# A change to a kernel

A Trainium2 kernel in Tile for eight cores. Each change is traced through the code before it is run; then its result is given, and at the end why.

## The inputs

From the reference program:

~~~python
kernel_name = 'mk_flamingo_gated_d1_seqx_r8_91030b'
~~~

The reference program's inputs, by name, type and shape, before any split over the cores:

~~~text
x: bfloat16 [16, 256, 128]
ctx_512: bfloat16 [16, 1601, 64]
g_xattn: bfloat16 [1]
g_ffn: bfloat16 [1]
L0_xattn_Wk: bfloat16 [128, 128]
L0_xattn_bk: bfloat16 [128]
L0_xattn_Wq: bfloat16 [128, 128]
L0_xattn_bq: bfloat16 [128]
L0_xattn_Wv: bfloat16 [128, 128]
L0_xattn_bv: bfloat16 [128]
L0_xattn_Wck: bfloat16 [64, 128]
L0_xattn_bck: bfloat16 [128]
L0_xattn_Wcq: bfloat16 [128, 128]
L0_xattn_bcq: bfloat16 [128]
L0_xattn_Wcv: bfloat16 [64, 128]
L0_xattn_bcv: bfloat16 [128]
L0_xattn_Wp: bfloat16 [128, 128]
L0_xattn_bp: bfloat16 [128]
L0_ffn_rw1: bfloat16 [128, 512]
L0_ffn_rb1: bfloat16 [512]
L0_ffn_rw2: bfloat16 [512, 8]
L0_ffn_rb2: bfloat16 [8]
L0_ffn_w1: bfloat16 [8, 128, 512]
L0_ffn_b1: bfloat16 [8, 512]
L0_ffn_w2: bfloat16 [8, 512, 128]
L0_ffn_b2: bfloat16 [8, 128]
~~~

## The kernel

This version passes the check below.

~~~python
import contextlib
from collections import deque
import concourse.bass as bass
import concourse.tile as tile
from concourse import mybir
BF = mybir.dt.bfloat16
F32 = mybir.dt.float32
I32 = mybir.dt.int32
ALU = mybir.AluOpType
ACT = mybir.ActivationFunctionType
AX = mybir.AxisListType
PSUM = bass.MemoryType.PSUM
MESH = ("core_a", "core_b", "hbm")
H, D, C, T = 16, 8, 128, 256
NB = 2
UB = 12
LAG = 2
SC = 1.0 / (8.0 ** 0.5)
def input_shard_spec():
    return {"x": (MESH, None, None), "ctx_512": (MESH, None, None)}
def kernel(tc, ins, outs):
    nc = tc.nc
    out = outs[0]
    V, S, G, PE, SP = nc.vector, nc.scalar, nc.gpsimd, nc.tensor, nc.sync
    with contextlib.ExitStack() as st:
        cp = st.enter_context(tc.tile_pool(name="const", bufs=1))
        wk = st.enter_context(tc.tile_pool(name="work", bufs=2))
        pp = st.enter_context(tc.tile_pool(name="probs", bufs=8))
        hp = st.enter_context(tc.tile_pool(name="hp", bufs=6))
        pa = st.enter_context(tc.tile_pool(name="pa", bufs=1, space=PSUM))
        banks = {nm: pa.tile([128, 512], F32, name=nm) for nm in ("acc", "bg")}
        slots = {"acc": (3, 144), "bg": (1, 512)}
        ps_stack = contextlib.ExitStack()
        ps = ps_stack.enter_context(tc.tile_pool(name="ps", bufs=2, space=PSUM))
        def sc_tile(name):
            return ps.tile([128, UB, 128], F32, name=name, tag="sc")
        def carve(bank, shape, dt, slot=0):
            w = slots[bank][1]
            lo = slot * w
            cols = 1
            for d in shape[1:]:
                cols *= d
            ap = banks[bank][0:shape[0], lo:lo + w]
            if dt != F32:
                ap = ap.bitcast(dt)
            ap = ap[:, 0:cols]
            if len(shape) == 3:
                ap = ap.rearrange("p (a b) -> p a b", b=shape[2])
            elif len(shape) == 4:
                ap = ap.rearrange("p (a b c) -> p a b c", b=shape[2], c=shape[3])
            return ap
        def bg_tile(shape, dt, name):
            return carve("bg", shape, dt)
        def acc_tile(shape, dt, slot):
            return carve("acc", shape, dt, slot)
        x_sb = cp.tile([128, 4, C], BF, name="x_sb")
        x_v = ins["x"][:].rearrange("b s c -> (b s) c").rearrange("(t p) c -> p t c", p=128)
        ctx = [cp.tile([128, 13, 64], BF, name=f"ctx{b}") for b in range(NB)]
        Wckv = cp.tile([128, 2, 256], BF, name="Wckv")
        def load_ctx(b, eng):
            eng.dma_start(out=ctx[b][:, 0:12, :], in_=ins["ctx_512"][b, 0:1536, :].rearrange("(p k) c -> p k c", k=12))
        def load_ctx_tail(b, eng):
            eng.dma_start(out=ctx[b][0:65, 12, :], in_=ins["ctx_512"][b, 1536:1601, :])
        def load_w(nm, eng, rows=128, cols=128):
            t = cp.tile([rows, cols], BF, name="w_" + nm)
            eng.dma_start(out=t[:], in_=ins[nm][:, :])
            return t
        def load_col(nm, eng):
            t = cp.tile([128, 1], BF, name="c_" + nm)
            eng.dma_start(out=t[:], in_=ins[nm][:].unsqueeze(1))
            return t
        SP.dma_start(out=x_sb[:, 0, :], in_=x_v[:, 0, :])
        load_ctx(0, SP)
        warm = cp.tile([128, 1], F32, name="warm")
        V.memset(warm[:], 0.0)
        S.activation(out=warm[:], in_=warm[:], func=ACT.Exp)
        for hf in range(2):
            S.dma_start(out=Wckv[64 * hf:64 * hf + 64, hf, 0:128], in_=ins["L0_xattn_Wck"][:, :])
            V.memset(Wckv[64 - 64 * hf:128 - 64 * hf, hf, :], 0.0)
        Wcq = load_w("L0_xattn_Wcq", SP)
        bck = load_col("L0_xattn_bck", SP)
        bcq = load_col("L0_xattn_bcq", SP)
        load_ctx_tail(0, SP)
        for hf in range(2):
            SP.dma_start(out=Wckv[64 * hf:64 * hf + 64, hf, 128:256], in_=ins["L0_xattn_Wcv"][:, :])
        SP.dma_start(out=x_sb[:, 1:4, :], in_=x_v[:, 1:4, :])
        Wq = load_w("L0_xattn_Wq", SP)
        bq = load_col("L0_xattn_bq", SP)
        Wk = load_w("L0_xattn_Wk", SP)
        bk = load_col("L0_xattn_bk", SP)
        Wv = load_w("L0_xattn_Wv", SP)
        load_ctx(1, SP)
        load_ctx_tail(1, SP)
        Wp = load_w("L0_xattn_Wp", SP)
        bv = load_col("L0_xattn_bv", SP)
        bcv = load_col("L0_xattn_bcv", SP)
        g2 = cp.tile([128, 2], BF, name="g2")
        SP.dma_start(out=g2[:, 0:1], in_=ins["g_xattn"][:].unsqueeze(0).broadcast_to([128, 1]))
        SP.dma_start(out=g2[:, 1:2], in_=ins["g_ffn"][:].unsqueeze(0).broadcast_to([128, 1]))
        bp = cp.tile([1, 128], BF, name="bp")
        SP.dma_start(out=bp[:], in_=ins["L0_xattn_bp"][:].unsqueeze(0))
        rb2 = cp.tile([1, 8], BF, name="rb2")
        SP.dma_start(out=rb2[:], in_=ins["L0_ffn_rb2"][:].unsqueeze(0))
        b2 = cp.tile([8, 128], BF, name="b2")
        SP.dma_start(out=b2[:], in_=ins["L0_ffn_b2"][:, :])
        w1raw = cp.tile([128, 9, 512], BF, name="w1raw")
        w127 = cp.tile([128, 9, 512], BF, name="w127")
        SP.dma_start(out=w1raw[:, 8, :], in_=ins["L0_ffn_rw1"][:, :])
        SP.dma_start(out=w127[:, 8, :], in_=ins["L0_ffn_rw1"][127:128, :].broadcast_to([128, 512]))
        SP.dma_start(out=w1raw[:, 0:8, :], in_=ins["L0_ffn_w1"][:].rearrange("e c h -> c e h"))
        SP.dma_start(out=w127[:, 0:8, :], in_=ins["L0_ffn_w1"][:].rearrange("e c h -> c e h")[127:128].broadcast_to([128, 8, 512]))
        w2 = cp.tile([128, 8, 4, C], BF, name="w2")
        for e in range(8):
            SP.dma_start(out=w2[:, e], in_=ins["L0_ffn_w2"][e].rearrange("(k p) c -> p k c", p=128))
        rw2 = cp.tile([128, 4, 8], BF, name="rw2")
        SP.dma_start(out=rw2[:], in_=ins["L0_ffn_rw2"][:].rearrange("(k p) e -> p k e", p=128))
        hmask = cp.tile([128, H], F32, name="hmask")
        G.memset(hmask[:], 1.0)
        G.affine_select(out=hmask[:], in_=hmask[:], pattern=[[-8, H]], compare_op=ALU.is_ge, fill=0.0, base=0, channel_multiplier=1)
        G.affine_select(out=hmask[:], in_=hmask[:], pattern=[[8, H]], compare_op=ALU.is_ge, fill=0.0, base=7, channel_multiplier=-1)
        hm = cp.tile([128, H, 128], BF, name="hm")
        for h0 in range(0, H, 8):
            S.copy(out=hm[:, h0:h0 + 8, :], in_=hmask[:, h0:h0 + 8].unsqueeze(2).broadcast_to([128, 8, 128]))
        ident = cp.tile([128, 128], BF, name="ident")
        V.memset(ident[:], 1.0)
        G.affine_select(out=ident[:], in_=ident[:], pattern=[[-1, 128]], compare_op=ALU.is_equal, fill=0.0, base=0, channel_multiplier=1)
        zer = cp.tile([128, 512], BF, name="zer")
        V.memset(zer[:], 0.0)
        ones1 = cp.tile([1, 128], BF, name="ones1")
        G.memset(ones1[:], 1.0)
        twos1 = cp.tile([1, 128], BF, name="twos1")
        G.memset(twos1[:], 2.0)
        v9c = [cp.tile([128, 12, H, 9], BF, name=f"v9c{b}") for b in range(NB)]
        v9s = cp.tile([128, 4, H, 9], BF, name="v9s")
        v9t = [cp.tile([128, 8, 2, 9], BF, name=f"v9t{b}") for b in range(NB)]
        v9l = [cp.tile([16, H, 9], BF, name=f"v9l{b}") for b in range(NB)]
        G.memset(v9c[0][:, :, :, 8:9], 1.0)
        for b in range(NB):
            G.memset(v9t[b][:], 0.0)
            for u in range(2):
                G.memset(v9t[b][64 * u:64 * u + 64, :, u, 8:9], 1.0)
        G.memset(v9s[:, :, :, 8:9], 1.0)
        G.memset(v9c[1][:, :, :, 8:9], 1.0)
        def ln_parts(src, dst, n, tagp):
            mv = cp.tile([128, n, 2], F32, name=tagp + "mv")
            var = cp.tile([128, n], F32, name=tagp + "var")
            y = cp.tile([128, n], F32, name=tagp + "y")
            tmp = cp.tile([128, n], F32, name=tagp + "tmp")
            sts = cp.tile([128, n, 6], F32, name=tagp + "st")
            def stats():
                for t in range(n):
                    V.bn_stats(out=sts[:, t, :], in_=src(t))
                for t in range(n):
                    V.bn_aggr(out=mv[:, t, :], in_=sts[:, t, :])
            def guess():
                V.tensor_scalar(out=var[:], in0=mv[:, :, 1], scalar1=1e-5, scalar2=None, op0=ALU.add)
                V.tensor_scalar(out=y[:].bitcast(I32), in0=var[:].bitcast(I32), scalar1=1, scalar2=None, op0=ALU.logical_shift_right)
                V.tensor_scalar(out=y[:].bitcast(I32), in0=y[:].bitcast(I32), scalar1=-1, scalar2=0x5F3759DF, op0=ALU.mult, op1=ALU.add)
            def newton():
                V.tensor_mul(out=tmp[:], in0=y[:], in1=y[:])
                V.scalar_tensor_tensor(out=tmp[:], in0=tmp[:], scalar=-0.5, in1=var[:], op0=ALU.mult, op1=ALU.mult)
                V.scalar_tensor_tensor(out=y[:], in0=tmp[:], scalar=1.5, in1=y[:], op0=ALU.add, op1=ALU.mult)
            def norm():
                for t in range(n):
                    V.tensor_scalar(out=dst(t), in0=src(t), scalar1=mv[:, t, 0:1], scalar2=y[:, t:t + 1], op0=ALU.subtract, op1=ALU.mult)
            return [stats, lambda: [guess(), newton()], newton, norm]
        def layer_norm(src, dst, n, tagp):
            for f in ln_parts(src, dst, n, tagp):
                f()
        xn = cp.tile([128, 4, C], BF, name="xn")
        xT = cp.tile([128, 512], BF, name="xT")
        bias_f = {}
        def fcol(nm, col):
            t = cp.tile([128, 1], F32, name="f_" + nm)
            V.tensor_copy(out=t[:], in_=col[:])
            bias_f[nm] = t
        kT = cp.tile([128, 512], BF, name="kT")
        qT = cp.tile([128, 512], BF, name="qT")
        cqT = cp.tile([128, 512], BF, name="cqT")
        cqbd = [cp.tile([128, H, 128], BF, name=f"cqbd{t}") for t in range(4)]
        qbd = [cp.tile([128, H, 128], BF, name=f"qbd{t}") for t in range(4)]
        def transpose_x(t0, n):
            p = bg_tile([128, n * 128], BF, "ptx")
            for t in range(t0, t0 + n):
                PE.transpose(out=p[:, (t - t0) * 128:(t - t0 + 1) * 128], in_=xn[:, t, :], identity=ident[:])
            V.tensor_copy(out=xT[:, t0 * 128:(t0 + n) * 128], in_=p)
        def proj(W, bias, dst, lo, n):
            p = bg_tile([128, 512], F32, "pproj")
            PE.matmul(p[:, 0:n], W[:], xT[:, lo:lo + n], start=True, stop=True)
            V.tensor_scalar(out=dst[:, lo:lo + n], in0=p[:, 0:n], scalar1=bias_f[bias][:], scalar2=None, op0=ALU.add)
        def blockdiag(dst, src, t, h0, n):
            V.tensor_tensor(out=dst[t][:, h0:h0 + n, :], in0=src[:, t * 128:(t + 1) * 128].unsqueeze(1).broadcast_to([128, n, 128]), in1=hm[:, h0:h0 + n, :], op=ALU.mult)
        def vproj():
            p = bg_tile([128, 4, 128], F32, "pv")
            for t in range(4):
                PE.matmul(p[:, t, :], xT[:, t * 128:(t + 1) * 128], Wv[:], start=True, stop=True)
            V.tensor_copy(out=v9s[:, :, :, 0:8], in_=p.rearrange("p t (h d) -> p t h d", d=8))
        cT = [cp.tile([128, 7, 128], BF, name=f"cT{b}") for b in range(NB)]
        ckT = [cp.tile([128, 1601], BF, name=f"ckT{b}") for b in range(NB)]
        klbd = [cp.tile([128, H], BF, name=f"klbd{b}") for b in range(NB)]
        Pm = [cp.tile([16, 256], BF, name=f"Pm{b}") for b in range(NB)]
        def copy(eng, out, in_):
            if eng is S:
                S.copy(out=out, in_=in_)
            else:
                eng.tensor_copy(out=out, in_=in_)
        def ctx_tr(b, pt, eng):
            for m in range(6):
                PE.transpose(out=pt[:, m, :], in_=ctx[b][:, 2 * m:2 * m + 2, :].rearrange("p k c -> p (k c)"), identity=ident[:])
            if b:
                PE.transpose(out=pt[0:64, 6, 0:65], in_=ctx[b][0:65, 12, :], identity=ident[0:65, 0:65])
            copy(eng, cT[b][:, 0:6, :], pt[:, 0:6, :])
            if b:
                copy(eng, cT[b][0:64, 6, 0:65], pt[0:64, 6, 0:65])
        def ctx_k(b, lo, hi, p, eng):
            a = lo
            while a < hi:
                hf, m = divmod(a, 6)
                w = min(4, hi - a, 6 - m)
                PE.matmul(p[:, (a - lo) * 128:(a - lo + w) * 128], Wckv[:, hf, 0:128], cT[b][:, m:m + w, :], start=True, stop=True)
                a += w
            o = ckT[b][:, lo * 128:hi * 128]
            if eng is S:
                S.activation(out=o, in_=p[:, 0:(hi - lo) * 128], func=ACT.Identity, bias=bias_f["bck"][:])
            else:
                V.tensor_scalar(out=o, in0=p[:, 0:(hi - lo) * 128], scalar1=bias_f["bck"][:], scalar2=None, op0=ALU.add)
        def ctx_v(b, j0):
            p = bg_tile([128, 4, 128], F32, "pcv")
            for j in range(j0, j0 + 4):
                hf, m = divmod(j, 6)
                PE.matmul(p[:, j - j0, :], cT[b][:, m, :], Wckv[:, hf, 128:256], start=True, stop=True)
            V.tensor_copy(out=v9c[b][:, j0:j0 + 4, :, 0:8], in_=p.rearrange("p j (h d) -> p j h d", d=8))
        def ctx_tr_tail(b):
            pt = bg_tile([128, 128], BF, "ptt")
            PE.transpose(out=pt[0:64, 0:65], in_=ctx[b][0:65, 12, :], identity=ident[0:65, 0:65])
            V.tensor_copy(out=cT[b][0:64, 6, 0:65], in_=pt[0:64, 0:65])
        def ctx_tail(b):
            cl = wk.tile([64, 16], BF, name="cl", tag="cl")
            V.tensor_copy(out=cl[:], in_=cT[b][0:64, 6, 64:65].broadcast_to([64, 16]))
            p = bg_tile([128, 512], F32, "ptail")
            PE.matmul(p[:, 0:65], Wckv[0:64, 0, 0:128], cT[b][0:64, 6, 0:65], start=True, stop=True)
            for hf in range(2):
                PE.matmul(p[64 * hf:64 * hf + 64, 128:256], cT[b][0:64, 6, 0:64], Wckv[0:64, 0, 128:256], start=True, stop=True)
            PE.matmul(p[0:16, 256:384], cl[:], Wckv[0:64, 0, 128:256], start=True, stop=True)
            V.tensor_scalar(out=ckT[b][:, 1536:1601], in0=p[:, 0:65], scalar1=bias_f["bck"][:], scalar2=None, op0=ALU.add)
            for u in range(2):
                V.tensor_copy(out=v9t[b][64 * u:64 * u + 64, :, u, 0:8], in_=p[64 * u:64 * u + 64, 128 + 64 * u:192 + 64 * u].rearrange("p (h d) -> p h d", d=8))
            V.tensor_tensor(out=v9l[b][:, :, 0:8], in0=p[0:16, 256:384].rearrange("p (h d) -> p h d", d=8), in1=ident[0:16, 0:16].unsqueeze(2).broadcast_to([16, H, 8]), op=ALU.mult)
            V.tensor_copy(out=v9l[b][:, :, 8], in_=ident[0:16, 0:16])
            klf = wk.tile([128, 1], F32, name="klf", tag="klf")
            V.tensor_copy(out=klf[:], in_=ckT[b][:, 1600:1601])
            V.tensor_scalar(out=klbd[b][:], in0=hmask[:], scalar1=klf[:], scalar2=None, op0=ALU.mult)
        def mini(b):
            p = bg_tile([16, 256], F32, "pmini")
            PE.matmul(p[:], klbd[b][:], cqT[:, b * T:(b + 1) * T], start=True, stop=True)
            S.activation(out=Pm[b][:], in_=p[:], func=ACT.Exp, scale=SC)
        tg = cp.tile([128, 2], F32, name="tg")
        def gates():
            S.activation(out=tg[:], in_=g2[:], func=ACT.Tanh)
            V.tensor_scalar(out=htf[:], in0=tg[:, 1:2], scalar1=0.5, scalar2=None, op0=ALU.mult)
        w1p = cp.tile([128, 9, 512], BF, name="w1p")
        def prep_w1():
            for e in (8, 0, 1, 2, 3, 4, 5, 6, 7):
                G.tensor_sub(out=w1p[:, e, :], in0=w1raw[:, e, :], in1=w127[:, e, :])
            SP.dma_start(out=w1p[127:128, 8, :], in_=ins["L0_ffn_rb1"][:].unsqueeze(0))
            SP.dma_start(out=w1p[127:128, 0:8, :], in_=ins["L0_ffn_b1"][:, :].unsqueeze(0))
        crow = cp.tile([1, 128], BF, name="crow")
        def prep_crow():
            bs = cp.tile([128, 1], BF, name="bs")
            V.tensor_add(out=bs[:], in0=bv[:], in1=bcv[:])
            p = bg_tile([1, 128], F32, "pcr")
            PE.matmul(p[:], bs[:], Wp[:], start=True, stop=True)
            V.tensor_add(out=crow[:], in0=p[:], in1=bp[:])
        x2 = cp.tile([128, 4, C], F32, name="x2")
        xn2 = cp.tile([128, 4, C], BF, name="xn2")
        x2T = [cp.tile([128, 128], BF, name=f"x2T{t}") for t in range(4)]
        ysc = {}
        def normalise(t, kind, acc):
            rec = wk.tile([128, H], F32, name="rec", tag="rec")
            V.reciprocal(out=rec[:], in_=acc[:, :, 8])
            y = wk.tile([128, H, 8], F32, name="y" + kind, tag="y" + kind)
            V.tensor_mul(out=y[:], in0=acc[:, :, 0:8], in1=rec[:].unsqueeze(2).broadcast_to([128, H, 8]))
            ysc[t, kind] = y
            if t < 3:
                V.memset(acc, 0.0)
        def chain(t):
            st_ = {}
            def a():
                y = wk.tile([128, C], BF, name="yb", tag="yb")
                V.tensor_add(out=y[:], in0=ysc[t, "c"][:].rearrange("p h d -> p (h d)"), in1=ysc[t, "s"][:].rearrange("p h d -> p (h d)"))
                st_["y"] = y
            def b():
                pt = bg_tile([128, 128], BF, "pty")
                PE.transpose(out=pt, in_=st_["y"][:], identity=ident[:])
                yT = wk.tile([128, 128], BF, name="yT", tag="yT")
                V.tensor_copy(out=yT[:], in_=pt)
                st_["yT"] = yT
            def c():
                po = bg_tile([128, 128], F32, "po")
                PE.matmul(po, st_["yT"][:], Wp[:], start=True, stop=False)
                PE.matmul(po, ones1[:], crow[:], start=False, stop=True)
                V.scalar_tensor_tensor(out=x2[:, t, :], in0=po, scalar=tg[:, 0:1], in1=x_sb[:, t, :], op0=ALU.mult, op1=ALU.add)
                layer_norm(lambda _: x2[:, t, :], lambda _: xn2[:, t, :], 1, f"ln2{t}")
                V.memset(xn2[:, t, 127:128], 1.0)
            def d():
                p2 = bg_tile([128, 128], BF, "pt2")
                PE.transpose(out=p2, in_=xn2[:, t, :], identity=ident[:])
                V.tensor_copy(out=x2T[t][:], in_=p2)
            return [a, b, c, d]
        out_sb = cp.tile([128, 4, C], BF, name="out_sb")
        oacc = cp.tile([128, 4, C], F32, name="oacc")
        we = cp.tile([128, 4, 8], F32, name="we")
        htf = cp.tile([128, 1], F32, name="htf")
        def router(t, h, half):
            r = {}
            def a():
                pl = bg_tile([128, 8], F32, "pl")
                for k in range(4):
                    PE.matmul(pl, h()[:, k, :], rw2[:, k, :], start=(k == 0), stop=False)
                PE.matmul(pl, ones1[:] if half == 1.0 else twos1[:], rb2[:], start=False, stop=True)
                lg = wk.tile([128, 8], F32, name="lg", tag="lg")
                V.tensor_copy(out=lg[:], in_=pl)
                mx = wk.tile([128, 8], F32, name="mx", tag="mx")
                V.max(out=mx[:], in_=lg[:])
                dd = wk.tile([128, 1], F32, name="dd", tag="dd")
                V.tensor_sub(out=dd[:], in0=mx[:, 0:1], in1=mx[:, 1:2])
                r.update(lg=lg, mx=mx, dd=dd)
            def b():
                th = wk.tile([128, 1], F32, name="th", tag="th")
                S.activation(out=th[:], in_=r["dd"][:], func=ACT.Tanh, scale=0.5 * half)
                thf = wk.tile([128, 1], F32, name="thf", tag="thf")
                V.tensor_scalar(out=thf[:], in0=th[:], scalar1=tg[:, 1:2], scalar2=None, op0=ALU.mult)
                p2f = wk.tile([128, 1], F32, name="p2f", tag="p2f")
                V.tensor_scalar(out=p2f[:], in0=thf[:], scalar1=-0.5, scalar2=htf[:], op0=ALU.mult, op1=ALU.add)
                wa = wk.tile([128, 8], F32, name="wa", tag="wa")
                wb = wk.tile([128, 8], F32, name="wb", tag="wb")
                V.tensor_scalar(out=wa[:], in0=r["lg"][:], scalar1=r["mx"][:, 1:2], scalar2=p2f[:], op0=ALU.is_ge, op1=ALU.mult)
                V.tensor_scalar(out=wb[:], in0=r["lg"][:], scalar1=r["mx"][:, 0:1], scalar2=thf[:], op0=ALU.is_ge, op1=ALU.mult)
                web = wk.tile([128, 8], BF, name="web", tag="web")
                V.tensor_add(out=web[:], in0=wa[:], in1=wb[:])
                V.tensor_add(out=we[:, t, :], in0=wa[:], in1=wb[:])
                r["web"] = web
            def c():
                pw = bg_tile([8, 128], BF, "pw")
                PE.transpose(out=pw, in_=r["web"][:], identity=ident[:])
                weT = wk.tile([8, 128], BF, name="weT", tag="weT")
                V.tensor_copy(out=weT[:], in_=pw)
                r["weT"] = weT
            def d():
                pq = bg_tile([128, 128], F32, "pq")
                PE.matmul(pq, r["weT"][:], b2[:], start=True, stop=True)
                V.tensor_add(out=oacc[:, t, :], in0=pq, in1=x2[:, t, :])
            return [a, b, c, d]
        def router_early(t):
            r = {}
            def hidden():
                p = bg_tile([128, 4, 128], F32, "phe")
                for k in range(4):
                    PE.matmul(p[:, k, :], w1p[:, 8, k * 128:(k + 1) * 128], x2T[t][:], start=True, stop=True)
                r["p"] = p
                mid["v"] = True
            def act():
                r["h"] = hp.tile([128, 4, 128], BF, name="hse", tag="hse", bufs=2)
                th = hp.tile([128, 4, 128], BF, name="tht", tag="tht", bufs=2)
                S.activation(out=th[:], in_=r["p"], func=ACT.Tanh, scale=0.5)
                V.scalar_tensor_tensor(out=r["h"][:], in0=th[:], scalar=1.0, in1=r["p"], op0=ALU.add, op1=ALU.mult)
                mid["v"] = False
            ra, rb, rc, rd = router(t, lambda: r["h"], 0.5)
            return [[(hidden, 1), (act, "pre"), (ra, 1), (rb, "pre"), (rc, 1), (rd, 1)]]
        out_v = out[:].rearrange("b s c -> (b s) c").rearrange("(r t p) c -> p r t c", r=8, p=128)
        def gather(t0, n):
            every = cp.tile([128, 8, n * C], BF, name=f"every{t0}")
            with tc.collective(replica_groups=[list(range(8))], shared_outs=[every[:]], sems=1) as cc:
                (recv,) = cc.sems
                cc.remote_dma_broadcast_einops(every[:], out_sb[:, t0:t0 + n, :].rearrange("p t c -> p (t c)"), remote_sem=recv, repeat="R p f -> S p R f")
                cc.wait_inc(recv, 16, acquire=[every[:]])
            for t in range(n):
                SP.dma_start(out=out_v[:, :, t0 + t, :], in_=every[:, :, t * C:(t + 1) * C])
        bgq = deque()
        cur = deque()
        side = deque()
        done = set()
        clock = {"side": 0}
        mid = {"v": False}
        def add(fn, *args, label=None, w=1):
            bgq.append([(fn, args, label, w)])
        def add_group(fns):
            bgq.append([(f, (), None, w) for f, w in fns])
        def peek():
            if not cur and bgq:
                cur.extend(bgq.popleft())
            return cur[0][3] if cur else None
        def step():
            if peek() is None:
                return 1
            fn, args, label, w = cur.popleft()
            fn(*args)
            if label:
                done.add(label)
            return w
        def pump_pre():
            if peek() == "pre":
                step()
                return True
            return False
        def pump():
            clock["side"] += 1
            if side and clock["side"] >= 2 and not mid["v"]:
                clock["side"] = 0
                f = side.popleft()
                if f:
                    f()
                    return
            for _ in range(2):
                if peek() == "pre" or step():
                    break
        def flush():
            while cur or bgq or side:
                if side and not mid["v"]:
                    f = side.popleft()
                    if f:
                        f()
                step()
        def need(label):
            while label not in done:
                step()
        def keep_warm(n, src):
            for _ in range(n):
                PE.matmul(banks["acc"][:], zer[:, 0:128], src, start=True, stop=True, skip_group_check=True)
        ms = contextlib.ExitStack()
        ms.enter_context(tc.manual_schedule(engines={mybir.EngineType.PE, mybir.EngineType.Activation, mybir.EngineType.DVE}))
        keep_warm(8, zer[:])
        layer_norm(lambda _: x_sb[:, 0, :], lambda _: xn[:, 0, :], 1, "ln1a")
        ctx_tr(0, ps.tile([128, 6, 128], BF, name="pt0", tag="sc"), S)
        keep_warm(2, ctx[0][:, 0:8, :])
        fcol("bck", bck)
        transpose_x(0, 1)
        keep_warm(2, ctx[0][:, 0:8, :])
        ctx_k(0, 0, 6, ps.tile([128, 768], F32, name="pk0", tag="sc"), S)
        fcol("bcq", bcq)
        proj(Wcq, "bcq", cqT, 0, 128)
        keep_warm(2, cT[0][:, 0:4, :])
        for h0 in range(0, 16, 4):
            blockdiag(cqbd, cqT, 0, h0, 4)
        def bgk():
            return bg_tile([128, 512], F32, "pkh")
        lp = ln_parts(lambda t: x_sb[:, 1 + t, :], lambda t: xn[:, 1 + t, :], 3, "ln1b")
        add(ctx_v, 0, 0, label="cv0_0")
        add(lp[0], w=0)
        add(lambda: ctx_k(0, 6, 10, bgk(), V), label="ck0_6")
        add(lp[1], w=0)
        add(ctx_v, 0, 4, label="cv0_4")
        add(lp[2], w=0)
        add(lambda: ctx_k(0, 10, 12, bgk(), V), label="ck0_10")
        add(lp[3], w=0)
        add(ctx_v, 0, 8, label="cv0_8")
        add(ctx_tr_tail, 0)
        add(transpose_x, 1, 3)
        add(ctx_tail, 0)
        add(proj, Wcq, "bcq", cqT, 128, 384, label="tail0")
        add(lambda: [fcol("bq", bq), fcol("bk", bk)], w=0)
        add(proj, Wk, "bk", kT, 0, 512)
        add(proj, Wq, "bq", qT, 0, 512)
        add(vproj)
        add(mini, 0, label="mini0")
        for h0 in range(0, 16, 8):
            add(blockdiag, qbd, qT, 0, h0, 8, label="self0" if h0 else None, w=0)
        for h0 in range(0, 16, 8):
            add(blockdiag, qbd, qT, 1, h0, 8, label="self1" if h0 else None, w=0)
        for h0 in range(0, 16, 8):
            add(blockdiag, cqbd, cqT, 1, h0, 8, label="cross1" if h0 else None, w=0)
        add(gates, w=0)
        add(prep_crow, label="crow")
        add(lambda: ctx_tr(1, bg_tile([128, 7, 128], BF, "ptb"), V))
        add(lambda: ctx_k(1, 0, 4, bgk(), V))
        add(ctx_v, 1, 0)
        add(lambda: ctx_k(1, 4, 8, bgk(), V))
        add(ctx_v, 1, 4)
        add(lambda: ctx_k(1, 8, 12, bgk(), V))
        add(ctx_v, 1, 8)
        add(ctx_tail, 1, label="tail1")
        add(mini, 1, label="mini1")
        for t in (2, 3):
            for nm, dst, src in (("self", qbd, qT), ("cross", cqbd, cqT)):
                for h0 in range(0, 16, 8):
                    add(blockdiag, dst, src, t, h0, 8, label=f"{nm}{t}" if h0 else None, w=0)
        add(prep_w1, w=0)
        done.add("cross0")
        blocks = []
        for t in range(4):
            sl = ([(t, "s0", 0, h) for h in range(H)] if t % 2 else []) + [(t, "sd", 0, h) for h in range(H)]
            cl = [(t, "c", j, h) for j in range(12) for h in range(H)] + [(t, "x", 0, h) for h in range(8)]
            blocks += cl + sl if t == 0 else sl + cl
        left = {}
        for t, kind, j, h in blocks:
            k = (t, "s" if kind[0] == "s" else "c")
            left[k] = left.get(k, 0) + 1
        accs = {}
        def get_acc(t, k):
            if (t, k) not in accs:
                acc = acc_tile([128, H, 9], F32, 0 if k == "c" else (1 if t else 2))
                accs[t, k] = acc
            return accs[t, k]
        def scores(unit):
            s = sc_tile("s")
            i = 0
            while i < len(unit):
                t, kind, j, h = unit[i]
                b = t // 2
                n = 1
                while i + n < len(unit) and (i + n) % 4 and unit[i + n] == (t, kind, j, h + n):
                    n += 1
                if kind == "c":
                    need(f"cross{t}")
                    if b == 0 and j >= 6:
                        need("ck0_6" if j < 10 else "ck0_10")
                    PE.matmul(s[:, i:i + n, :], ckT[b][:, j * 128:j * 128 + 128], cqbd[t][:, h:h + n, :], start=True, stop=True)
                elif kind == "x":
                    need(f"tail{b}")
                    for u in range(2):
                        PE.matmul(s[64 * u:64 * u + 64, i:i + n, :], ckT[b][:, 1536:1600], cqbd[t][:, 8 * u + h:8 * u + h + n, :], start=True, stop=True)
                else:
                    need(f"self{t}")
                    k0 = b * T if kind == "s0" else t * 128
                    PE.matmul(s[:, i:i + n, :], kT[:, k0:k0 + 128], qbd[t][:, h:h + n, :], start=True, stop=True)
                i += n
            return s
        def mask(unit, P):
            i = 0
            while i < len(unit):
                n = 1
                if unit[i][1] == "sd":
                    while i + n < len(unit) and unit[i + n][1] == "sd":
                        n += 1
                    G.affine_select(out=P[:, i:i + n, :], in_=P[:, i:i + n, :], pattern=[[0, n], [1, 128]], compare_op=ALU.is_ge, fill=0.0, base=0, channel_multiplier=-1)
                i += n
        def pvs(unit, P):
            ended = []
            for i, (t, kind, j, h) in enumerate(unit):
                b = t // 2
                k = "s" if kind[0] == "s" else "c"
                acc = get_acc(t, k)
                if kind == "c":
                    if b == 0:
                        need(f"cv0_{j // 4 * 4}")
                    PE.matmul(acc[:, h, :], P[:, i, :], v9c[b][:, j, h, :], start=False, stop=False, skip_group_check=True)
                elif kind == "x":
                    if h == 0:
                        need(f"mini{b}")
                        PE.matmul(acc.rearrange("p h d -> p (h d)"), Pm[b][:, (t % 2) * 128:(t % 2) * 128 + 128], v9l[b][:].rearrange("p h d -> p (h d)"), start=False, stop=False, skip_group_check=True)
                    PE.matmul(acc.rearrange("p (u h) d -> p u h d", u=2)[:, :, h, :], P[:, i, :], v9t[b][:, h], start=False, stop=False, skip_group_check=True)
                else:
                    kt = 2 * b if kind == "s0" else t
                    PE.matmul(acc[:, h, :], P[:, i, :], v9s[:, kt, h, :], start=False, stop=False, skip_group_check=True)
                left[t, k] -= 1
                if left[t, k] == 0:
                    ended.append((t, k, acc))
            for t, k, acc in ended:
                normalise(t, k, acc)
                if left[t, "c"] == 0 and left[t, "s"] == 0 and t < 3:
                    cs = chain(t)
                    side.extend(cs[0:3] + [None] + cs[3:])
                    side.append(lambda t=t: [add_group(g) for g in router_early(t)])
        units = [blocks[i:i + UB] for i in range(0, len(blocks), UB)]
        pend = deque()
        for ui, unit in enumerate(units):
            s = scores(unit)
            n = len(unit)
            P = pp.tile([128, UB, 128], BF, name="P", tag="P")
            pre = pump_pre()
            S.activation(out=P[:, 0:n, :], in_=s[:, 0:n, :], func=ACT.Exp, scale=SC)
            mask(unit, P)
            pend.append((unit, P))
            if len(pend) > (5 if ui < 8 else LAG):
                pvs(*pend.popleft())
                if len(pend) > LAG:
                    pvs(*pend.popleft())
            if not pre:
                pump()
        while pend:
            pvs(*pend.popleft())
        flush()
        ps_stack.close()
        fh = st.enter_context(tc.tile_pool(name="fh", bufs=2, space=PSUM))
        fo = st.enter_context(tc.tile_pool(name="fo", bufs=2, space=PSUM))
        hid = {}
        pbank = {}
        seq = [(t, e) for t in range(3) for e in range(8)] + [(3, 8)] + [(3, e) for e in range(8)]
        steps = chain(3)
        r3 = router(3, lambda: hid[3, 8], 1.0)
        at = {0: [steps[0]], 1: [steps[1]], 2: [steps[2]], 6: [steps[3]], 13: [r3[0]], 14: [r3[1]], 15: [r3[2]], 16: [r3[3]]}
        def expert_out(t, e):
            if e % 4 == 0:
                pbank[t] = fo.tile([128, 4, C], F32, name="poe", tag="poe")
            po = pbank[t][:, e % 4, :]
            for k in range(4):
                PE.matmul(po, hid[t, e][:, k, :], w2[:, e, k, :], start=(k == 0), stop=(k == 3))
            if e % 4 == 3:
                for ee in range(e - 3, e + 1):
                    dst = oacc if ee < 7 else out_sb
                    V.scalar_tensor_tensor(out=dst[:, t, :], in0=pbank[t][:, ee % 4, :], scalar=we[:, t, ee:ee + 1], in1=oacc[:, t, :], op0=ALU.mult, op1=ALU.add)
        outq = deque()
        pairs = [seq[i:i + 2] for i in range(0, len(seq), 2)]
        n = len(pairs)
        for i in range(n + 2):
            if i < n:
                items = pairs[i]
                p = fh.tile([128, 8, 128], F32, name="ph", tag="ph")
                for a, (t, e) in enumerate(items):
                    for k in range(4):
                        PE.matmul(p[:, 4 * a + k, :], w1p[:, e, k * 128:(k + 1) * 128], x2T[t][:], start=True, stop=True)
                h = hp.tile([128, 8, 128], BF, name="hT", tag="hT")
                m = 4 * len(items)
                S.activation(out=h[:, 0:m, :], in_=p[:, 0:m, :], func=ACT.Silu)
                for a, (t, e) in enumerate(items):
                    hid[t, e] = h[:, 4 * a:4 * a + 4, :]
                outq.append(items)
            for f in at.get(i, []):
                f()
            if i >= 2:
                for t, e in outq.popleft():
                    if e < 8:
                        expert_out(t, e)
                        if e == 7 and t:
                            gather(*{1: (0, 2), 2: (2, 1), 3: (3, 1)}[t])
        ms.close()
~~~

## The check

Each version is built for the chip and then run in the instruction-level simulator with its race detector on. The run must end, and the outputs must be finite and agree with the reference within bounds. A version can fail by a data race, a semaphore race, a deadlock, NaN or inf, wrong values, a read of memory that it has not written, or a refusal by the build. The simulator fills memory that was never written with NaN and refuses most reads of bytes that still belong to an earlier tile. Tile gives a tile its slot at its first write; tiles of one tag take their slots in the order in which the code first writes them, while other ready work may be reordered; a deadlock over slots is found when the kernel is built.

## Change 1, to the kernel above

~~~diff
--- before.py
+++ after.py
@@ -257,7 +257,6 @@
         tg = cp.tile([128, 2], F32, name="tg")
         def gates():
             S.activation(out=tg[:], in_=g2[:], func=ACT.Tanh)
-            V.tensor_scalar(out=htf[:], in0=tg[:, 1:2], scalar1=0.5, scalar2=None, op0=ALU.mult)
         w1p = cp.tile([128, 9, 512], BF, name="w1p")
         def prep_w1():
             for e in (8, 0, 1, 2, 3, 4, 5, 6, 7):
@@ -265,9 +264,11 @@
             SP.dma_start(out=w1p[127:128, 8, :], in_=ins["L0_ffn_rb1"][:].unsqueeze(0))
             SP.dma_start(out=w1p[127:128, 0:8, :], in_=ins["L0_ffn_b1"][:, :].unsqueeze(0))
         crow = cp.tile([1, 128], BF, name="crow")
+        bs = cp.tile([128, 1], BF, name="bs")
+        def prep_small():
+            V.tensor_add(out=bs[:], in0=bv[:], in1=bcv[:])
+            V.tensor_scalar(out=htf[:], in0=tg[:, 1:2], scalar1=0.5, scalar2=None, op0=ALU.mult)
         def prep_crow():
-            bs = cp.tile([128, 1], BF, name="bs")
-            V.tensor_add(out=bs[:], in0=bv[:], in1=bcv[:])
             p = bg_tile([1, 128], F32, "pcr")
             PE.matmul(p[:], bs[:], Wp[:], start=True, stop=True)
             V.tensor_add(out=crow[:], in0=p[:], in1=bp[:])
@@ -300,13 +301,19 @@
                 PE.matmul(po, st_["yT"][:], Wp[:], start=True, stop=False)
                 PE.matmul(po, ones1[:], crow[:], start=False, stop=True)
                 V.scalar_tensor_tensor(out=x2[:, t, :], in0=po, scalar=tg[:, 0:1], in1=x_sb[:, t, :], op0=ALU.mult, op1=ALU.add)
-                layer_norm(lambda _: x2[:, t, :], lambda _: xn2[:, t, :], 1, f"ln2{t}")
+                lp[0]()
+            lp = ln_parts(lambda _: x2[:, t, :], lambda _: xn2[:, t, :], 1, f"ln2{t}")
+            def c2():
+                lp[1]()
+            def c3():
+                lp[2]()
+                lp[3]()
                 V.memset(xn2[:, t, 127:128], 1.0)
             def d():
                 p2 = bg_tile([128, 128], BF, "pt2")
                 PE.transpose(out=p2, in_=xn2[:, t, :], identity=ident[:])
                 V.tensor_copy(out=x2T[t][:], in_=p2)
-            return [a, b, c, d]
+            return [a, b, c, c2, c3, d]
         out_sb = cp.tile([128, 4, C], BF, name="out_sb")
         oacc = cp.tile([128, 4, C], F32, name="oacc")
         we = cp.tile([128, 4, 8], F32, name="we")
@@ -408,9 +415,8 @@
             if side and clock["side"] >= 2 and not mid["v"]:
                 clock["side"] = 0
                 f = side.popleft()
-                if f:
-                    f()
-                    return
+                f()
+                return
             for _ in range(2):
                 if peek() == "pre" or step():
                     break
@@ -418,8 +424,7 @@
             while cur or bgq or side:
                 if side and not mid["v"]:
                     f = side.popleft()
-                    if f:
-                        f()
+                    f()
                 step()
         def need(label):
             while label not in done:
@@ -469,8 +474,6 @@
             add(blockdiag, qbd, qT, 1, h0, 8, label="self1" if h0 else None, w=0)
         for h0 in range(0, 16, 8):
             add(blockdiag, cqbd, cqT, 1, h0, 8, label="cross1" if h0 else None, w=0)
-        add(gates, w=0)
-        add(prep_crow, label="crow")
         add(lambda: ctx_tr(1, bg_tile([128, 7, 128], BF, "ptb"), V))
         add(lambda: ctx_k(1, 0, 4, bgk(), V))
         add(ctx_v, 1, 0)
@@ -478,8 +481,11 @@
         add(ctx_v, 1, 4)
         add(lambda: ctx_k(1, 8, 12, bgk(), V))
         add(ctx_v, 1, 8)
+        add(gates, w="pre")
         add(ctx_tail, 1, label="tail1")
+        add(prep_small, w=0)
         add(mini, 1, label="mini1")
+        add(prep_crow, label="crow")
         for t in (2, 3):
             for nm, dst, src in (("self", qbd, qT), ("cross", cqbd, cqT)):
                 for h0 in range(0, 16, 8):
@@ -559,7 +565,7 @@
                 normalise(t, k, acc)
                 if left[t, "c"] == 0 and left[t, "s"] == 0 and t < 3:
                     cs = chain(t)
-                    side.extend(cs[0:3] + [None] + cs[3:])
+                    side.extend(cs)
                     side.append(lambda t=t: [add_group(g) for g in router_early(t)])
         units = [blocks[i:i + UB] for i in range(0, len(blocks), UB)]
         pend = deque()
@@ -577,6 +583,9 @@
                     pvs(*pend.popleft())
             if not pre:
                 pump()
+            if ui >= len(units) - 3:
+                for _ in range(2):
+                    PE.matmul(banks["bg"][:], zer[:, 0:128], zer[:], start=True, stop=True, skip_group_check=True)
         while pend:
             pvs(*pend.popleft())
         flush()
@@ -585,20 +594,23 @@
         fo = st.enter_context(tc.tile_pool(name="fo", bufs=2, space=PSUM))
         hid = {}
         pbank = {}
-        seq = [(t, e) for t in range(3) for e in range(8)] + [(3, 8)] + [(3, e) for e in range(8)]
+        seq = [(t, e) for t in range(2) for e in range(8)] + [(3, 8)] + [(t, e) for t in (2, 3) for e in range(8)]
         steps = chain(3)
         r3 = router(3, lambda: hid[3, 8], 1.0)
-        at = {0: [steps[0]], 1: [steps[1]], 2: [steps[2]], 6: [steps[3]], 13: [r3[0]], 14: [r3[1]], 15: [r3[2]], 16: [r3[3]]}
+        at = {0: [steps[0]], 1: [steps[1]], 2: [steps[2]], 3: [steps[3]], 4: [steps[4]], 5: [steps[5]], 9: [r3[0]], 10: [r3[1]], 11: [r3[2]], 12: [r3[3]]}
+        opair = {"po": None, "held": []}
         def expert_out(t, e):
-            if e % 4 == 0:
-                pbank[t] = fo.tile([128, 4, C], F32, name="poe", tag="poe")
-            po = pbank[t][:, e % 4, :]
+            if not opair["held"]:
+                opair["po"] = fo.tile([128, 2, C], F32, name="poe", tag="poe")
+            i = len(opair["held"])
+            opair["held"].append((t, e))
             for k in range(4):
-                PE.matmul(po, hid[t, e][:, k, :], w2[:, e, k, :], start=(k == 0), stop=(k == 3))
-            if e % 4 == 3:
-                for ee in range(e - 3, e + 1):
-                    dst = oacc if ee < 7 else out_sb
-                    V.scalar_tensor_tensor(out=dst[:, t, :], in0=pbank[t][:, ee % 4, :], scalar=we[:, t, ee:ee + 1], in1=oacc[:, t, :], op0=ALU.mult, op1=ALU.add)
+                PE.matmul(opair["po"][:, i, :], hid[t, e][:, k, :], w2[:, e, k, :], start=(k == 0), stop=(k == 3))
+        def drain_pair():
+            for i, (t, e) in enumerate(opair["held"]):
+                dst = oacc if e < 7 else out_sb
+                V.scalar_tensor_tensor(out=dst[:, t, :], in0=opair["po"][:, i, :], scalar=we[:, t, e:e + 1], in1=oacc[:, t, :], op0=ALU.mult, op1=ALU.add)
+            opair["held"] = []
         outq = deque()
         pairs = [seq[i:i + 2] for i in range(0, len(seq), 2)]
         n = len(pairs)
@@ -618,9 +630,11 @@
             for f in at.get(i, []):
                 f()
             if i >= 2:
-                for t, e in outq.popleft():
-                    if e < 8:
-                        expert_out(t, e)
-                        if e == 7 and t:
-                            gather(*{1: (0, 2), 2: (2, 1), 3: (3, 1)}[t])
+                items = [it for it in outq.popleft() if it[1] < 8]
+                for t, e in items:
+                    expert_out(t, e)
+                drain_pair()
+                for t, e in items:
+                    if e == 7 and t:
+                        gather(*{1: (0, 2), 2: (2, 1), 3: (3, 1)}[t])
         ms.close()
~~~

### Trace

1. The diff, in order.
 - `gates` loses the `htf` write; `tg` is still written there.
 - `bs` becomes an outer `const` tile; new `prep_small` writes `bs` and `htf`; `prep_crow` only reads `bs`.
 - `chain` splits `c` into `c`, `c2`, `c3`, giving six functions; the `ln_parts` tiles come from `const`.
 - `pump` and `flush` drop the `None` test; `side.extend(cs)` no longer inserts `None`.
 - `add(gates)` and `add(prep_crow)` move from before `ctx_tr(1)` to around `ctx_tail(1)`, gates with weight "pre", `prep_small` with weight 0.
 - Two filler matmuls per unit go into `banks["bg"]` for the last three units.
 - `seq`, `at`, `expert_out`, `drain_pair` and the tail of the final loop change; the PSUM tag `poe` goes from [128,4,C] to [128,2,C].

2. Names. `htf` is created after `gates` and `prep_small` are defined, but both run later through the queue, so the closure resolves. `lp` in `chain` is assigned after `def c` and before `return`, so `lp[0]()` resolves. `cs` holds no `None`, and the other side entries are functions, so dropping the test is harmless. Closed.

3. Who writes `crow` and `tg` before their first read? Readers in `chain.c`: `PE.matmul(po, ones1[:], crow[:], start=False, stop=True)` and `scalar=tg[:, 0:1]`. The only writers are `prep_crow` (`V.tensor_add(out=crow[:], ...)`) and `gates` (`S.activation(out=tg[:], ...)`). Nothing calls `need("crow")`. So the order depends on the counts in `pump`.

4. When `chain(0)` enters `side`. Row t=0 has 12·16 + 8 + 16 = 216 blocks, which is exactly 18 units of 12, so unit 17 ends it. The `pend` lengths:
 - After ui 4: 5. At ui 5: 6, two pops, 4.
 - ui 6: 5, no pop. ui 7: 6, two pops, 4.
 - ui 8: 5, two pops, 3. ui 9: 4, two pops, 2.
 - From ui 10: one append and one pop, so unit ui−2 is popped.
 Unit 17 is therefore popped at ui 19, before that iteration's `pump()`, and `chain(0)` is appended to `side` there.

5. Background steps by ui. `pump` runs at most two steps and stops after one of nonzero weight.
 - ui 0 `ctx_v(0,0)`; ui 1 `lp[0]` and `ck0_6`; ui 2 `lp[1]` and `cv0_4`; ui 3 `lp[2]` and `ck0_10`; ui 4 `lp[3]` and `cv0_8`.
 - ui 5 `ctx_tr_tail`; ui 6 `transpose_x`; ui 7 `ctx_tail(0)`; ui 8 `proj` to `cqT` (tail0).
 - ui 9 `fcol` pair and `proj` k; ui 10 `proj` q; ui 11 `vproj`; ui 12 `mini(0)`.
 - ui 13 two blockdiags (self0); ui 14 self1; ui 15 cross1.
 - ui 16 `ctx_tr(1)`; ui 17 `ctx_k(1,0,4)`; ui 18 `ctx_v(1,0)`.
 In the old order `gates` and `prep_crow` took ui 16, well before any chain.

6. Does a `need` hurry the queue on? `ck0_6` is asked for in unit 8 (block 96), `ck0_10` in unit 13 (block 160), tail0 and self0 in unit 16, self1 in unit 18 (block 216), cross1 in unit 20 (block 248). All are already in `done`. `mini0` is asked for at the pop of unit 16 (ui 18), also done. The next label beyond them is self2 at block 448, unit 37. So nothing advances the queue early.

7. From ui 19. `clock["side"]` has only grown, so it is at least 2 and `mid["v"]` is False.
 - ui 19: side `a`, clock 0.
 - ui 20: clock 1, background `ctx_k(1,4,8)`.
 - ui 21: side `b`.
 - ui 22: background `ctx_v(1,4)`.
 - ui 23: side `c`.
 At ui 23 the queue still holds `ctx_k(1,8,12)`, `ctx_v(1,8)`, `gates`, `ctx_tail(1)`, `prep_small`, `mini(1)` and `prep_crow`. So `c` is traced with neither `crow` nor `tg` ever written.

8. Could the scheduler reorder this into safety? Dependencies are tracked from traced accesses, so a read traced before the only write becomes a write-after-read, with the write behind the read. PE and DVE are also under `tc.manual_schedule`. `crow` and `tg` each have one tile in a `bufs=1` pool and no earlier writer or DMA. The read meets bytes never written, on any schedule. This one stands.

9. Are `htf` and `bs` in order among themselves? The queue runs `gates` ("pre"), `ctx_tail`, `prep_small`, `mini`, `prep_crow`. `step` on "pre" returns a truthy value, and `pump_pre` takes it before the Exp. Internally this order is right; it simply arrives too late for `chain(0).c`.

10. Filler matmuls in `bg` for ui 72 to 74: is a live value overwritten? A router `hidden` result could be held in `bg` until `act` runs in a later "pre" slot. The last `router_early` in the main loop is for t=1 or t=2; t=2 ends at block 664, unit 55, and is popped at ui 57. Its seven side entries take alternate pumps to about ui 69 to 70, so its group can overlap ui 72. If `hidden` precedes a filler and `act` follows it, the zero product would replace `r["p"]`. This is a possible second fault, later than step 7.

11. Final phase. `seq` has 16 + 1 + 16 = 33 entries, 17 pairs. Pair 8 is (3,8),(2,0); `x2T[3]` comes at i=5, before i=8. `r3[0]` at i=9 reads `hid[3,8]`; `r3[3]` at i=12 writes `oacc[:,3]`; pair 12 is (2,7),(3,0), evacuated at i=14. Pair 8 drains a single item and pair 16 is (3,7) alone. Each group of four matmuls completes before the next starts in the bank, so the start flags do no harm. `poe` at 1 KiB still takes one bank per buffer. `gather` follows `drain_pair`, so `out_sb` is written first. Sound.

12. Weighing. The read in step 7 is certain and comes at ui 23, long before the possible overwrite of step 10. `crow` (and `tg`) is read by `chain(0)` before any instruction writes it. The forecast is a refused read of unwritten memory; the same bytes, if let through as NaN, would show as NaN.

Verdict before the run: it reads memory that it has not written, or goes out of bounds (chance of passing: 4 in 100).

### Result

The version read memory that it had not written, or went out of bounds.

~~~text
concourse.bass_interp.WorkerFailure: Worker process crashed during simulation: 1 (exit code 1), 2 (exit code 1), 3 (exit code 1), 4 (exit code 1), 5 (exit code 1), 6 (exit code 1), 7 (exit code 1), 8 (exit code 1)
Worker 1 raised RuntimeError: Attempt to read data for sbuf tensor crow_236 (id: 66) accessed memory that's uninitialized
(The other workers' errors are in this exception's `raised`, and on stderr.)
~~~

## Why change 1 failed

Another version passed the same check. Against the failing version:

~~~diff
--- before.py
+++ after.py
@@ -297,6 +297,7 @@
                 V.tensor_copy(out=yT[:], in_=pt)
                 st_["yT"] = yT
             def c():
+                need("crow")
                 po = bg_tile([128, 128], F32, "po")
                 PE.matmul(po, st_["yT"][:], Wp[:], start=True, stop=False)
                 PE.matmul(po, ones1[:], crow[:], start=False, stop=True)
@@ -474,18 +475,18 @@
             add(blockdiag, qbd, qT, 1, h0, 8, label="self1" if h0 else None, w=0)
         for h0 in range(0, 16, 8):
             add(blockdiag, cqbd, cqT, 1, h0, 8, label="cross1" if h0 else None, w=0)
+        add(gates, w="pre")
         add(lambda: ctx_tr(1, bg_tile([128, 7, 128], BF, "ptb"), V))
+        add(prep_small, w=0)
         add(lambda: ctx_k(1, 0, 4, bgk(), V))
+        add(prep_crow, label="crow")
         add(ctx_v, 1, 0)
         add(lambda: ctx_k(1, 4, 8, bgk(), V))
         add(ctx_v, 1, 4)
         add(lambda: ctx_k(1, 8, 12, bgk(), V))
         add(ctx_v, 1, 8)
-        add(gates, w="pre")
         add(ctx_tail, 1, label="tail1")
-        add(prep_small, w=0)
         add(mini, 1, label="mini1")
-        add(prep_crow, label="crow")
         for t in (2, 3):
             for nm, dst, src in (("self", qbd, qT), ("cross", cqbd, cqT)):
                 for h0 in range(0, 16, 8):
~~~

`chain(t).c` executes `PE.matmul(po, ones1[:], crow[:], start=False, stop=True)`. The only writer of `crow` is `prep_crow`, which change 1 queued behind `mini(1)`. No line demanded it: the failing version has no `need("crow")`.

Unit 17 ends t=0 and is popped at ui 19, so `a`, `b`, `c` run at ui 19, 21 and 23. Background work advances only at ui 20 and 22, to `ctx_k(1,4,8)` and `ctx_v(1,4)`. By the same alternation, with `gates` taking ui 27 through `pump_pre`, `prep_crow` would come at ui 33. The read of `crow` is thus issued with no write before it, and the message names `crow_236`. `tg`, read next in `c`, was unwritten too. In the original kernel `gates` and `prep_crow` both ran at ui 16.

The deciding rule comes from the code and the message: a read issued before its only write meets uninitialised bytes.

The moved `add` lines are the cure. `gates` now runs at ui 16, `prep_small` at ui 18 and `prep_crow` at ui 20. `need("crow")` finds the label done at ui 23 and remains as a guard, and it also covers `tg`, queued earlier.

A chip would be harmed (not run): stale SBUF bytes in `crow` and `tg` would enter `x2`.

The trace in hindsight. Steps 3 to 7 decided it, and their counts hold: unit 17 popped at ui 19, `c` at ui 23, seven items up to and including `prep_crow` still queued.

Step 10 is false in "This is a possible second fault". Counting on, the t=1 group is queued at ui 53. The t=2 side entries run at ui 58 to 70, `hidden` at ui 71, and `act` in `pump_pre` at ui 72, ahead of that iteration's fillers. `ra` at ui 73 also copies `pl` into `lg` before its fillers. No live `bg` value is overwritten. The passing version has the same timing from ui 38 and the same fillers, and no such fault. The failing run stopped too early to test this, but the passing run agrees with the count.

To carry over. When a change moves a one-time producer later in a hand-paced work queue, count the iteration at which each consumer in the other queue runs. Check that a `need` label or the count puts every producer (`crow`, `tg`) first.
